# Handshake between the vector engine, the scatter DMAs and the reload in the path that sorts unsorted edges

A Trainium2 kernel in raw Bass, reviewed for correctness before it was run.

## The reference

~~~python
import numpy as np
import jax
import jax.numpy as jnp
def _softmax(x, axis=-1):
    return jax.nn.softmax(x, axis=axis)
def _gelu(x):
    return jax.nn.gelu(x, approximate=True)
def _silu(x):
    return jax.nn.silu(x)
def _sigmoid(x):
    return jax.nn.sigmoid(x)
def _layernorm(x, axis=-1, eps=1e-05):
    m = jnp.mean(x, axis=axis, keepdims=True)
    v = jnp.var(x, axis=axis, keepdims=True)
    return (x - m) / jnp.sqrt(v + eps)
def _scatter_add(tgt, idx, src, axis=0):
    return tgt.at[idx].add(src)
def _segment_sum(src, seg, n):
    return jax.ops.segment_sum(src, seg, n)
kernel_name = 'mk_gps_d1_gnn_r8_030bc3'
def setup_inputs(seed: int=0):
    np.random.seed(seed)
    _w = jnp.asarray
    def _rec_inputs():
        import jax
        import jax.numpy as jnp
        _gk = jax.random.key(seed)
        x = -0.0001126 + 1 * jax.random.normal(jax.random.fold_in(_gk, 1), (3750, 256), jnp.float32)
        src = jax.random.randint(jax.random.fold_in(_gk, 2), (60000,), 0, 3750, jnp.int32)
        dst = jax.random.randint(jax.random.fold_in(_gk, 3), (60000,), 0, 3750, jnp.int32)
        _o = jnp.argsort(dst, stable=True)
        src = src[_o]
        dst = dst[_o]
        edge_type_8 = jax.random.randint(jax.random.fold_in(_gk, 12), (60000,), 0, 8, jnp.int32)
        return (x, src, dst, edge_type_8)
    x, src, dst, edge_type_8 = _rec_inputs()
    def _L0_gnn_setup():
        import jax, jax.numpy as jnp
        import numpy as np
        N_NODES = 3750
        N_EDGES = 60000
        IN_FEAT = 256
        OUT_FEAT = 256
        N_RELS = 8
        N_HEADS = 4
        HEAD_DIM = OUT_FEAT // N_HEADS
        LEAKY_SLOPE = 0.2
        key = jax.random.key(seed)
        ks = jax.random.split(key, 8)
        inputs = jax.random.normal(ks[0], (N_NODES, IN_FEAT), dtype=jnp.float32)
        conv_weights = jax.random.normal(ks[1], (N_RELS, N_HEADS, IN_FEAT, HEAD_DIM), dtype=jnp.float32) * (1.0 / np.sqrt(IN_FEAT))
        attn_l = jax.random.normal(ks[2], (N_RELS, N_HEADS, HEAD_DIM), dtype=jnp.float32) * 0.1
        attn_r = jax.random.normal(ks[3], (N_RELS, N_HEADS, HEAD_DIM), dtype=jnp.float32) * 0.1
        h_bias = jax.random.normal(ks[4], (OUT_FEAT,), dtype=jnp.float32) * 0.02
        edge_src = jax.random.randint(ks[5], (N_EDGES,), 0, N_NODES, dtype=jnp.int32)
        edge_dst = jax.random.randint(ks[6], (N_EDGES,), 0, N_NODES, dtype=jnp.int32)
        edge_type = jax.random.randint(ks[7], (N_EDGES,), 0, N_RELS, dtype=jnp.int32)
        return {'inputs': inputs, 'conv_weights': conv_weights, 'attn_l': attn_l, 'attn_r': attn_r, 'h_bias': h_bias, 'edge_src': edge_src, 'edge_dst': edge_dst, 'edge_type': edge_type}
    _L0_gnn_all = _L0_gnn_setup()
    _L0_gnn_in = {k: v for k, v in _L0_gnn_all.items() if k in ('conv_weights', 'attn_l', 'attn_r', 'h_bias')}
    del _L0_gnn_all
    def _L0_mix_setup():
        import jax, jax.numpy as jnp
        import numpy as np
        MIDC = 256
        HEADS = 8
        HEADC = MIDC // HEADS
        EPS = 1e-05
        def _ln(x, gamma, beta):
            mu = jnp.mean(x, axis=-1, keepdims=True)
            var = jnp.var(x, axis=-1, keepdims=True)
            return (x - mu) * jax.lax.rsqrt(var + EPS) * gamma + beta
        key = jax.random.key(seed)
        ks = jax.random.split(key, 8)
        B, HW, C = (8, 512, MIDC)
        s = 1.0 / np.sqrt(C)
        return {'x': jax.random.normal(ks[0], (B, HW, C), jnp.float32), 'w_qkv': jax.random.normal(ks[1], (C, 3 * C), jnp.float32) * s, 'b_qkv': jnp.zeros((3 * C,), jnp.float32), 'kln_g': jnp.ones((HEADC,), jnp.float32), 'kln_b': jnp.zeros((HEADC,), jnp.float32), 'vln_g': jnp.ones((HEADC,), jnp.float32), 'vln_b': jnp.zeros((HEADC,), jnp.float32), 'w1': jax.random.normal(ks[2], (C, C), jnp.float32) * s, 'b1': jnp.zeros((C,), jnp.float32), 'w2': jax.random.normal(ks[3], (C, C), jnp.float32) * s, 'b2': jnp.zeros((C,), jnp.float32)}
    _L0_mix_all = _L0_mix_setup()
    _L0_mix_in = {k: v for k, v in _L0_mix_all.items() if k in ('w_qkv', 'b_qkv', 'kln_g', 'kln_b', 'vln_g', 'vln_b', 'w1', 'b1', 'w2', 'b2')}
    del _L0_mix_all
    def _L0_ffn_setup():
        import jax, jax.numpy as jnp
        import numpy as np
        B, S, D = (8, 512, 256)
        H = 4 * D
        CAPACITY = 0.5
        key = jax.random.key(seed)
        ks = jax.random.split(key, 6)
        x = jax.random.normal(ks[0], (B, S, D), dtype=jnp.float32)
        attention_mask = jnp.zeros((B, 1, 1, S), dtype=jnp.float32)
        wr = jax.random.normal(ks[1], (D, 1), dtype=jnp.float32) * 0.02
        br = jnp.zeros((1,), dtype=jnp.float32)
        w1 = jax.random.normal(ks[2], (D, H), dtype=jnp.float32) * 0.02
        b1 = jnp.zeros((H,), dtype=jnp.float32)
        w2 = jax.random.normal(ks[3], (H, D), dtype=jnp.float32) * 0.02
        b2 = jnp.zeros((D,), dtype=jnp.float32)
        return {'x': x, 'attention_mask': attention_mask, 'wr': wr, 'br': br, 'w1': w1, 'b1': b1, 'w2': w2, 'b2': b2}
    _L0_ffn_all = _L0_ffn_setup()
    _L0_ffn_in = {k: v for k, v in _L0_ffn_all.items() if k in ('attention_mask', 'wr', 'br', 'w1', 'b1', 'w2', 'b2')}
    del _L0_ffn_all
    return {'x': x, 'src': src, 'dst': dst, 'edge_type_8': edge_type_8, 'L0_gnn_conv_weights': _L0_gnn_in['conv_weights'], 'L0_gnn_attn_l': _L0_gnn_in['attn_l'], 'L0_gnn_attn_r': _L0_gnn_in['attn_r'], 'L0_gnn_h_bias': _L0_gnn_in['h_bias'], 'L0_mix_w_qkv': _L0_mix_in['w_qkv'], 'L0_mix_b_qkv': _L0_mix_in['b_qkv'], 'L0_mix_kln_g': _L0_mix_in['kln_g'], 'L0_mix_kln_b': _L0_mix_in['kln_b'], 'L0_mix_vln_g': _L0_mix_in['vln_g'], 'L0_mix_vln_b': _L0_mix_in['vln_b'], 'L0_mix_w1': _L0_mix_in['w1'], 'L0_mix_b1': _L0_mix_in['b1'], 'L0_mix_w2': _L0_mix_in['w2'], 'L0_mix_b2': _L0_mix_in['b2'], 'L0_ffn_attention_mask': _L0_ffn_in['attention_mask'], 'L0_ffn_wr': _L0_ffn_in['wr'], 'L0_ffn_br': _L0_ffn_in['br'], 'L0_ffn_w1': _L0_ffn_in['w1'], 'L0_ffn_b1': _L0_ffn_in['b1'], 'L0_ffn_w2': _L0_ffn_in['w2'], 'L0_ffn_b2': _L0_ffn_in['b2']}
def reference(x, src, dst, edge_type_8, L0_gnn_conv_weights, L0_gnn_attn_l, L0_gnn_attn_r, L0_gnn_h_bias, L0_mix_w_qkv, L0_mix_b_qkv, L0_mix_kln_g, L0_mix_kln_b, L0_mix_vln_g, L0_mix_vln_b, L0_mix_w1, L0_mix_b1, L0_mix_w2, L0_mix_b2, L0_ffn_attention_mask, L0_ffn_wr, L0_ffn_br, L0_ffn_w1, L0_ffn_b1, L0_ffn_w2, L0_ffn_b2):
    import jax
    import jax.numpy as jnp
    def _L0_gnn_ref(inputs, conv_weights, attn_l, attn_r, h_bias, edge_src, edge_dst, edge_type):
        import jax, jax.numpy as jnp
        import numpy as np
        N_NODES = 3750
        N_EDGES = 60000
        IN_FEAT = 256
        OUT_FEAT = 256
        N_RELS = 8
        N_HEADS = 4
        HEAD_DIM = OUT_FEAT // N_HEADS
        LEAKY_SLOPE = 0.2
        feat_all = jnp.einsum('ni,rhid->rnhd', inputs, conv_weights)
        feat_src_e = feat_all[edge_type, edge_src]
        feat_dst_e = feat_all[edge_type, edge_dst]
        el = jnp.sum(feat_src_e * attn_l[edge_type], axis=-1)
        er = jnp.sum(feat_dst_e * attn_r[edge_type], axis=-1)
        e = jax.nn.leaky_relu(el + er, negative_slope=LEAKY_SLOPE)
        m = jax.ops.segment_max(e, edge_dst, num_segments=N_NODES)
        ex = jnp.exp(e - m[edge_dst])
        denom = jax.ops.segment_sum(ex, edge_dst, num_segments=N_NODES)
        alpha = ex / denom[edge_dst]
        h = jax.ops.segment_sum(alpha[..., None] * feat_src_e, edge_dst, num_segments=N_NODES)
        h = h.reshape(N_NODES, OUT_FEAT) + h_bias
        return h
    def _L0_mix_ref(x, w_qkv, b_qkv, kln_g, kln_b, vln_g, vln_b, w1, b1, w2, b2):
        import jax, jax.numpy as jnp
        import numpy as np
        MIDC = 256
        HEADS = 8
        HEADC = MIDC // HEADS
        EPS = 1e-05
        def _ln(x, gamma, beta):
            mu = jnp.mean(x, axis=-1, keepdims=True)
            var = jnp.var(x, axis=-1, keepdims=True)
            return (x - mu) * jax.lax.rsqrt(var + EPS) * gamma + beta
        B, HW, C = x.shape
        bias = x
        qkv = (x @ w_qkv + b_qkv).reshape(B, HW, HEADS, 3 * HEADC)
        qkv = qkv.transpose(0, 2, 1, 3)
        q, k, v = jnp.split(qkv, 3, axis=-1)
        k = _ln(k, kln_g, kln_b)
        v = _ln(v, vln_g, vln_b)
        kv = jnp.einsum('bhnd,bhne->bhde', k, v) / HW
        out = jnp.einsum('bhnd,bhde->bhne', q, kv)
        out = out.transpose(0, 2, 1, 3).reshape(B, HW, C)
        ret = out + bias
        h = jax.nn.gelu(ret @ w1 + b1, approximate=False)
        return h @ w2 + b2 + bias
    def _L0_ffn_ref(x, attention_mask, wr, br, w1, b1, w2, b2):
        import jax, jax.numpy as jnp
        import numpy as np
        B, S, D = (8, 512, 256)
        H = 4 * D
        CAPACITY = 0.5
        b, s, d = x.shape
        weights = (jnp.einsum('bsd,do->bso', x, wr) + br)[..., 0]
        k = max(1, int(CAPACITY * s))
        kk = k - 1 if k > 1 else 1
        _, idx = jax.lax.top_k(weights, k)
        sel_idx = idx[:, :kk]
        sel = jnp.take_along_axis(x, sel_idx[:, :, None], axis=1)
        h = jax.nn.gelu(jnp.einsum('bkd,dh->bkh', sel, w1) + b1)
        y = jnp.einsum('bkh,hd->bkd', h, w2) + b2
        w_sel = jnp.take_along_axis(weights, sel_idx, axis=1)
        y = y * w_sel[..., None]
        batch_idx = jnp.arange(b)[:, None]
        processed = jnp.zeros_like(x).at[batch_idx, sel_idx].set(y)
        return processed + x
    xn = _layernorm(x, axis=-1)
    x = x + _L0_gnn_ref(xn, L0_gnn_conv_weights, L0_gnn_attn_l, L0_gnn_attn_r, L0_gnn_h_bias, src, dst, edge_type_8) + _L0_mix_ref(xn[None], L0_mix_w_qkv, L0_mix_b_qkv, L0_mix_kln_g, L0_mix_kln_b, L0_mix_vln_g, L0_mix_vln_b, L0_mix_w1, L0_mix_b1, L0_mix_w2, L0_mix_b2)[0]
    x = x + _L0_ffn_ref(_layernorm(x, axis=-1)[None], L0_ffn_attention_mask, L0_ffn_wr, L0_ffn_br, L0_ffn_w1, L0_ffn_b1, L0_ffn_w2, L0_ffn_b2)[0]
    return x
_drawn_inputs = setup_inputs
def setup_inputs(seed=0):
    import zlib
    import numpy as np
    out = dict(_drawn_inputs(seed))
    spreads = {'L0_mix_b_qkv': (0.0, 0.1),
     'L0_mix_kln_g': (1.0, 0.6),
     'L0_mix_kln_b': (0.0, 0.452),
     'L0_mix_vln_g': (1.0, 0.592),
     'L0_mix_vln_b': (0.0, 0.401),
     'L0_mix_b1': (0.0, 0.1),
     'L0_mix_b2': (0.0, 0.1),
     'L0_ffn_b1': (0.0, 0.8),
     'L0_ffn_b2': (0.0, 0.8)}
    factors = {'L0_gnn_h_bias': 6.274, 'L0_ffn_wr': 5.632, 'L0_ffn_w1': 6.19, 'L0_ffn_w2': 5.811}
    for name, (base, spread) in spreads.items():
        noise = np.random.default_rng([zlib.crc32(name.encode()), seed]).standard_normal(out[name].shape)
        drawn = base * np.exp(spread * noise) if base else spread * noise
        out[name] = jnp.asarray(drawn.astype(out[name].dtype))
    for name, factor in factors.items():
        out[name] = (out[name] * factor).astype(out[name].dtype)
    return out
~~~

## The kernel before

This version passed the check below.

Parts that the change does not touch are left out, as marked.

~~~python
from contextlib import ExitStack
import concourse.bass as bass
from concourse import mybir
F32 = mybir.dt.float32
BF16 = mybir.dt.bfloat16
I32 = mybir.dt.int32
ALU = mybir.AluOpType
ACT = mybir.ActivationFunctionType
AX = mybir.AxisListType
SUM = bass.bass_isa.ReduceOp.add
N, D = 3750, 256
P = 125
W = N // P
K = D // 128
R, H, HD = 8, 4, 64
HC = HD + 1
ROW = H * HC
E = 60000
J = 8
CH = P * J
NC = E // CH
PIECES = 3
U = 4
JV = 4
MH, MD = 8, 32
F = 4 * D
FC = F // 128
BLK = 3
NB = W // BLK
BN = BLK * P
AHEAD = 4
TOPK = N // 2 - 1
EPS = 1e-5
NEG = -1e30
PARTS = ((0, 112), (112, P))
DIGIT = 4
CANDS = 1 << DIGIT
ROUNDS = 32 // DIGIT
# ... lines 39 to 55 left out
def graph_layer(nc, a, out):
    with ExitStack() as ctx:
        def sb(name, shape, dt=F32):
            return ctx.enter_context(nc.sbuf_tensor(name, shape, dt))
        def sem(name):
            return ctx.enter_context(nc.semaphore(name))
        table = nc.dram_tensor("feature_table", (N * R, ROW), F32).ap()
        dst_ends = nc.dram_tensor("dst_of_chunks", (2, NC), I32).ap()
        attended = nc.dram_tensor("attended", (N + P, ROW), F32).ap()
        er_table = nc.dram_tensor("dst_scores", (N + P, PIECES * R * H), BF16).ap()
        dst_pad = nc.dram_tensor("dst_padded", (1, E + 2), I32).ap()
        sort_key = nc.dram_tensor("sort_key", (1, E), F32).ap()
        sorted_src, sorted_typ = (nc.dram_tensor(name, (1, E + 2), I32).ap() for name in ("sorted_src", "sorted_typ"))
# ... lines 69 to 137 left out
        for i in range(4):
            pair = ctx.enter_context(nc.psum_tensor(f"bank{2 * i}", [128, 2, 512], F32))
# ... lines 140 to 242 left out
        edge_staged = sem("edge_staged")
        edge_scattered = sem("edge_scattered")
        sorted_ends_copied = sem("sorted_ends_copied")
        sorted_loaded = sem("sorted_loaded")
# ... lines 247 to 367 left out
        def settle(eng):
            eng.sem_inc(settled, 1)
        def chunks(eng, body, windows=False):
            known = []
            def load(c):
                return eng.value_load(hi[0:1, bass.ds(c, 1)], min_val=0, max_val=W - 1)
            def chunk(c, n, u):
                if not windows:
                    return body(c, n, u)
                later = []
                body(c, n, u, known[-5:], lambda: later.append(load(c + 3)))
                known.extend(later)
            if windows:
                known += [None, None, load(0), load(1), load(2)]
            for u in range(U):
                chunk(u, 0, u)
            kept = [eng.alloc_register(f"window{k}_{eng.engine.name}") for k in range(5)] if windows else []
            for reg, value in zip(kept, known[-5:]):
                eng.reg_mov(reg, value)
            with eng.Fori(1, NC // U - 1) as n:
                known = [eng.snap(reg, min_val=0, max_val=W - 1) for reg in kept]
                for u in range(U):
                    chunk(n * U + u, n, u)
                for reg, value in zip(kept, known[-5:]):
                    eng.reg_mov(reg, value)
            known = [eng.snap(reg, min_val=0, max_val=W - 1) for reg in kept]
            for u in range(U):
                chunk(NC - U + u, NC // U - 1, u)
            return known[-5:]
        def second_half(eng, norm, hidden, rows, between=None):
            norm(0, 0)
            hidden(0, 0)
            norm(1, 1)
            def pair(i, last=False):
                hidden(2 * i + 1, 1)
                if not last:
                    norm(2 * i + 2, 0)
                rows(2 * i, 0)
                if last and between:
                    between()
                if not last:
                    norm(2 * i + 3, 1)
                    hidden(2 * i + 2, 0)
                rows(2 * i + 1, 1)
            pair(0)
            with eng.Fori(1, NB // 2 - 2) as i:
                pair(i)
            pair(NB // 2 - 2)
            pair(NB // 2 - 1, last=True)
        def within(eng, reg, value, most):
            eng.reg_mov(reg, value)
            return eng.snap(reg, min_val=0, max_val=most)
        def further(eng, lo, up, body):
            with eng.If(lo < up):
                with eng.Fori(lo + 1, up + 1) as w:
                    body(w)
        @block.sync
        def _(sp):
            sp.dma_start(dram(dst_pad, 1, [[N, 16], [1, N]]), dram(a["dst"], 0, [[N, 16], [1, N]])).then_inc(dst_copied, 16)
            sp.wait_ge(consts_ready, 1)
            for at in (0, E + 1):
                sp.dma_start(dst_pad[0:1, at:at + 1], sentinel[:, :]).then_inc(dst_copied, 16)
            sp.wait_ge(attn_loaded[1], 16)
            sp.wait_ge(dst_copied, 48)
            def load_edges(src, typ, at, ends_copied, loaded):
                sp.dma_start(dst10[0:P], dram(dst_pad, 0, [[J, P], [CH, NC], [1, J + 2]])).then_inc(loaded, 16)
                for i, end in enumerate((1, CH)):
                    sp.dma_start(dst_ends[i:i + 1, :], dram(dst_pad, end, [[0, 1], [CH, NC]]), allow_slow_non_contiguous=True)\
                      .then_inc(ends_copied, 16)
                for ap, to in ((src, src_t), (typ, typ_t)):
                    sp.dma_start(to[0:P], dram(ap, at, [[J, P], [CH, NC], [1, J]])).then_inc(loaded, 16)
                sp.wait_ge(ends_copied, 32)
                sp.dma_start(ends[0:P], dram(dst_ends, 0, [[0, P], [1, 2 * NC]])).then_inc(loaded, 16)
            load_edges(a["src"], a["edge_type_8"], 0, first_copied, edges_loaded)
            sp.dma_start(w1m[:, :, :], a["L0_mix_w1"].rearrange("(k p) n -> p k n", p=128)).then_inc(mixw_loaded, 16)
            sp.dma_start(w2m[:, :, :], a["L0_mix_w2"].rearrange("(k p) n -> p k n", p=128)).then_inc(mixw_loaded, 16)
            for h in range(MH):
                sp.dma_start(bq[h % 4 * MD:(h % 4 + 1) * MD, h // 4:h // 4 + 1],
                             dram(a["L0_mix_b_qkv"], h * 3 * MD, [[1, MD], [1, 1]])).then_inc(mixw_loaded, 16)
            for to, name, n in ((b1m, "L0_mix_b1", K), (b1f, "L0_ffn_b1", FC)):
                for k in range(n):
                    sp.dma_start(to[:, k:k + 1], dram(a[name], k * 128, [[1, 128], [1, 1]])).then_inc(mixw_loaded, 16)
            sp.wait_ge(descents_ready, 1)
            sp.dma_start(descents_row[:, :], descents[0:P, :], allow_slow_non_contiguous=True).then_inc(descents_loaded, 16)
            sp.wait_ge(unsorted_ready, 1)
            settle(sp)
            with sp.If(sp.value_load(unsorted[0:1, 0:1], min_val=0, max_val=1) > 0):
                sp.wait_ge(keys_ready, 1)
                sp.dma_start(dram(sort_key, 0, [[J, P], [CH, NC], [1, J]]), key[0:P]).then_inc(keys_written, 16)
                sp.wait_ge(keys_written, 16)
                with sp.Fori(0, NC) as piece:
                    sp.wait_ge(key_row_used, piece + 1)
                    settle(sp)
                    sp.dma_start(key_row, dram(sort_key, piece * CH, [[0, 128], [1, CH]])).then_inc(key_row_loaded, 16)
                sp.wait_ge(edge_scattered, 16 * 3 * J * NC + 1)
                load_edges(sorted_src, sorted_typ, 1, sorted_ends_copied, sorted_loaded)
            sp.wait_ge(zeros_ready, 1)
            sp.dma_start(attended.rearrange("(p i) c -> p i c", p=P),
                         summed[0][0:P].unsqueeze(1).to_broadcast([P, (N + P) // P, ROW])).then_inc(zeroed, 16)
            sp.dma_start(er_table[N:N + P, :], summed[0][0:P, 0:PIECES * R * H // 2].bitcast(BF16)).then_inc(zeroed, 16)
            def write_table(i):
                for u in range(2):
                    t = 2 * i + u
                    sp.wait_ge(feat_even_out, 2 * t + 2)
                    sp.wait_ge(feat_odd_out, 2 * t + 2)
                    for p0, p1 in PARTS:
                        sp.dma_start(
                            table[bass.ds(t * P * R + p0 * R, (p1 - p0) * R), :].rearrange("(p r) c -> p r c", r=R),
                            stage[u][p0:p1]).then_inc(table_written[u], 16)
                    sp.wait_ge(er_split, t + 1)
                    sp.dma_start(er_table[bass.ds(t * P, P), :], er_out_row[0:P, u].rearrange("p q r -> p (q r)"))\
                      .then_inc(er_written[u], 16)
            with sp.Fori(0, W // 2) as i:
                write_table(i)
            sp.wait_ge(feat_even_done, 2 * W)
            sp.wait_ge(feat_odd_done, 2 * W)
            sp.wait_ge(er_done, W)
            sp.dma_start(w1f, a["L0_ffn_w1"].rearrange("(k p) f -> p k f", p=128)).then_inc(ffnw_loaded, 16)
            sp.dma_start(w2f, a["L0_ffn_w2"].rearrange("(f p) n -> p f n", p=128)).then_inc(ffnw_loaded, 16)
            sp.wait_ge(consts_ready, 2)
            sp.dma_start(bias_rows[:, 1, :], dram(a["L0_ffn_wr"], 0, [[0, 128], [1, D]])).then_inc(wr_loaded, 16)
            sp.dma_start(br[:, :], dram(a["L0_ffn_br"], 0, [[0, 128], [1, 1]])).then_inc(wr_loaded, 16)
            sp.wait_ge(mix_added, W)
            sp.wait_ge(masks_ready, 1)
            sp.wait_ge(zeroed, 32)
            for u in range(2):
                sp.wait_ge(er_written[u], 16 * (W // 2))
            spare_sp = sp.alloc_register("spare_sp")
            def first_of(c):
                return sp.value_load(first_node[0:1, bass.ds(c, 1)], min_val=0, max_val=N - 1)
            def spans_of(c):
                return (sp.value_load(hi[0:1, bass.ds(c + i, 1)], min_val=0, max_val=W - 1) for i in range(2))
            def load_chunk(c, u):
                node0 = first_of(c)
                wait(sp, scores_done, c - 1)
                settle(sp)
                sp.dma_start(dst_row[u % 2], dram(dst_pad, c * CH + 1, [[0, 128], [1, CH]]))\
                  .then_inc(dst_row_loaded[u % 2], 16)
                sp.dma_start(er_now[0:P, u % 2].rearrange("p q r -> p (q r)"), er_table[bass.ds(node0, P), :])\
                  .then_inc(er_now_loaded[u % 2], 16)
            def load_further(c):
                lo, up = spans_of(c)
                def load_span(w):
                    at = within(sp, spare_sp, first_of(c) + (w - lo) * P, N - 1)
                    sp.wait_ge(er_further, w)
                    settle(sp)
                    sp.dma_start(er_far[0:P].rearrange("p q r -> p (q r)"),
                                 er_table[bass.ds(at, P), :])\
                      .then_inc(er_far_loaded, 16)
                further(sp, lo, up, load_span)
            def store_first(c, u, lo):
                node0 = first_of(c)
                sp.wait_ge(kept_first, c + 1)
                if not isinstance(c, int) or c >= 1:
                    sp.wait_ge(sums_written, 16 * (c + lo))
                settle(sp)
                sp.dma_start(attended[bass.ds(node0, P), :], summed[u % 2][0:P]).then_inc(sums_written, 16)
            def store(c, u):
                lo, up = spans_of(c)
                with sp.If(lo >= up):
                    store_first(c, u, lo)
            def store_long(c, u):
                lo, up = spans_of(c)
                with sp.If(lo < up):
                    store_first(c, u, lo)
                    with sp.Fori(lo + 1, up + 1) as w:
                        at = within(sp, spare_sp, first_of(c) + (w - lo) * P, N - 1)
                        sp.wait_ge(kept_further, w + 1)
                        settle(sp)
                        sp.wait_ge(sums_written, 16 * (c + w))
                        settle(sp)
                        sp.dma_start(attended[bass.ds(at, P), :],
                                     summed[u % 2][0:P]).then_inc(sums_written, 16)
            def chunk_sp(c, n, u):
                load_chunk(c, u)
                if not isinstance(c, int) or c >= U:
                    store(c - U, u)
                if not isinstance(c, int) or c >= U - 1:
                    store_long(c - U + 1, (u + 1) % U)
                load_further(c)
            chunks(sp, chunk_sp)
            for u in range(U):
                store(NC - U + u, u)
                if u + 1 < U:
                    store_long(NC - U + u + 1, u + 1)
            all_further = sp.value_load(hi[0:1, NC:NC + 1], min_val=0, max_val=W - 1)
            sp.wait_ge(sums_written, 16 * (all_further + NC))
            for g, (w0, w1) in enumerate(((0, 2 * BLK), (2 * BLK, W))):
                for p0, p1 in PARTS:
                    sp.dma_start(acc[p0:p1, w0:w1, :],
                                 attended[0:N, :].rearrange("(w p) c -> p w c", p=P)[p0:p1, w0:w1, :])\
                      .then_inc(sums_loaded[g], 16)
            with sp.Fori(0, NB) as b:
                sp.wait_ge(rows_done, b * BLK + BLK)
                for p0, p1 in PARTS:
# ... lines 563 to 566 left out
        def _(pool):
# ... lines 568 to 583 left out
            own(g.affine_select(out=upto[:, :], in_=upto[:, :], compare_op=ALU.is_ge, fill=0.0,
                                base=0, pattern=[[1, 128]], channel_multiplier=-1))
            g.sem_inc(idents_ready, 1)
            pool.wait_ge(attn_loaded[1], 16)
            for k in range(K):
# ... lines 589 to 595 left out
            def window_pair(i):
                for u in range(2):
# ... lines 598 to 609 left out
                    own(g.tensor_tensor(kv_s[0:P, u, :], kv_s[0:P, u, :], bet[0:P, :], ALU.add))
                    g.sem_inc(kv_scaled, 1)
            window_pair(0)
            pool.wait_ge(unsorted_ready, 1)
            settle(pool)
            with pool.If(pool.value_load(unsorted[0:1, 0:1], min_val=0, max_val=1) > 0):
                g.iota(place_row, [[1, CH]], base=0, channel_multiplier=0, allow_small_or_imprecise_dtypes=True)
                g.iota(place_col, [[1, J]], base=0, channel_multiplier=J, allow_small_or_imprecise_dtypes=True)\
                 .then_inc(places_ready, 1)
                with pool.Fori(0, NC) as c:
                    pool.wait_ge(edge_staged, c + 1)
                    settle(pool)
                    for j in range(J):
                        for q, to in enumerate((dst_pad, sorted_src, sorted_typ)):
                            g.indirect_dma_start(dram(to, 0, [[1, E + 2], [1, 1]]),
                                                 bass.IndirectOffsetOnAxis(ap=edge_now[0:P, 0, j:j + 1], axis=0),
                                                 edge_now[0:P, 1 + q, j:j + 1], None).then_inc(edge_scattered, 16)
            with pool.Fori(1, W // 2) as i:
                window_pair(i)
            for u in range(2):
# ... lines 630 to 640 left out
            def add_y(b):
                for i in range(BLK):
# ... lines 643 to 646 left out
                    g.tensor_tensor(rows, rows, xn_t[0:P, i, :], ALU.add).then_inc(y_added, 1)
            with pool.Fori(0, NB) as b:
                add_y(b)
            with pool.Fori(0, ROUNDS + 1) as r:
                pool.wait_ge(counted, r + 1)
                settle(pool)
                g.partition_all_reduce(total[:, :], count[:, :], 128, SUM).then_inc(totalled, 1)
            with pool.Fori(0, W) as t:
                pool.wait_ge(ffn_z_out, t + 1)
                settle(pool)
# ... lines 657 to 659 left out
        def _(act):
# ... lines 661 to 722 left out
            window_pair_act(0)
            with act.Fori(1, W // 2 - 2) as i:
                window_pair_act(i)
            window_pair_act(W // 2 - 2, stats=False)
# ... lines 727 to 745 left out
            for u in range(2):
                mix_hidden(u, u)
            with act.Fori(1, NB // 2) as i:
                for u in range(2):
                    mix_hidden(2 * i + u, u)
            act.sem_inc(kept_further, 1)
            act.wait_ge(zeroed, 32)
            def copy_pens(c, n, u):
# ... lines 754 to 764 left out
            def keep_long(c, u, lo, up):
                with act.If(lo < up):
                    keep_first(c, u, lo)
                    with act.Fori(lo + 1, up + 1) as w:
                        act.wait_ge(sum_further, w + 1)
                        act.wait_ge(sums_written, 16 * (c + w))
# ... lines 771 to 828 left out
        def _(pe):
# ... lines 830 to 886 left out
            window_pair_pe(0)
            with pe.Fori(1, W // 2 - 1) as i:
                window_pair_pe(i)
            window_pair_pe(W // 2 - 1, last=True)
# ... lines 891 to 936 left out
            mix_pair(0)
            with pe.Fori(1, NB // 2 - 1) as i:
                mix_pair(i)
            mix_pair(NB // 2 - 1, last=True)
            pe.wait_ge(masks_ready, 1)
            pe.wait_ge(mix_added, W)
            pe.sem_inc(er_further, 1)
            pe.sem_inc(sum_further, 1)
            def sum_er(c, n, u, lo, up):
                v = u % 2
# ... lines 947 to 1068 left out
        def _(dve):
# ... lines 1070 to 1077 left out
            def row_stats(k, t, n):
# ... lines 1079 to 1085 left out
                stat_own(v_.tensor_copy(mv[0:P, bass.ds(t, n), :], mv2[0:P, 0:n, :]))
                dve.sem_inc(var_ready, 1)
            def invert_std(k, t, n):
                dve.wait_ge(std_ready, k + 1)
# ... lines 1090 to 1120 left out
            own(ins)
            for k in range(K):
                for i in range(2):
                    ins = v_.scalar_tensor_tensor(
                        wkv[:, k, i * D:(i + 1) * D].rearrange("p (h d) -> p h d", d=MD),
                        var16[:, k, :].rearrange("p (h s) -> p h s", s=2)[:, :, i].unsqueeze(2).to_broadcast([128, MH, MD]),
                        -1.0 / MD, heads[:, k, :, 1 + i, :], ALU.mult, ALU.add)
            own(ins)
            bheads = brow.rearrange("p (h s d) -> p h s d", s=3, d=MD)
            own(v_.tensor_reduce(var16[0:1, 0, :].rearrange("p (h s) -> p h s", s=2), bheads[:, :, 1:3, :], AX.X, ALU.add))
            for i in range(2):
                ins = v_.scalar_tensor_tensor(
                    bkv[:, i * D:(i + 1) * D].rearrange("p (h d) -> p h d", d=MD),
                    var16[0:1, 0, :].rearrange("p (h s) -> p h s", s=2)[:, :, i].unsqueeze(2).to_broadcast([1, MH, MD]),
                    -1.0 / MD, bheads[:, :, 1 + i, :], ALU.mult, ALU.add)
            own(ins)
            fold_src(1)
            dve.sem_inc(src_folded, 1)
            v_.memset(summed[0][0:P], 0.0)
            v_.memset(summed[1][0:P], 0.0).then_inc(zeros_ready, 1)
            er_own = Steps(dve, er_step, settle)
            def window_pair_dve(i, last=False, stats=True):
                for u in range(2):
                    t = 2 * i + u
                    wait(dve, table_written[u], 32 * i)
                    for q in range(2):
                        dve.wait_ge(feat_odd_done, 2 * t + q + 1)
                        v_.tensor_copy(stage[u][0:P, 4 * q + 2:4 * q + 4, :], feat_ps[1][0:P]).then_inc(feat_odd_out, 1)
                    if isinstance(t, int) and t == 0:
                        fold_dst()
                    if u == 0 and not last and not (isinstance(i, int) and i == 0):
                        invert_std(i, 2 * i + 2, 2)
                    if not last:
                        normalise(t + 2, u)
                    if stats and u == 0:
                        row_stats(i + 1, 2 * i + AHEAD, 2)
                    dve.wait_ge(er_done, t + 1)
                    v_.tensor_copy(er_row[0:P, 0, :], banks[u][0:P, 256:256 + R * H]).then_inc(er_out, 1)
                    dve.wait_ge(er_out, t + 1)
                    wait(dve, er_written[u], 16 * i)
                    er_own.at(4 * t)
                    for q in range(PIECES - 1):
                        er_own(v_.tensor_copy(er_out_row[0:P, u, q, :], er_row[0:P, q, :]))
                        er_own(v_.tensor_tensor(er_row[0:P, q + 1, :], er_row[0:P, q, :], er_out_row[0:P, u, q, :], ALU.subtract))
                    v_.tensor_copy(er_out_row[0:P, u, PIECES - 1, :], er_row[0:P, PIECES - 1, :]).then_inc(er_split, 1)
                    dve.wait_ge(sq_ready, t + 1)
                    v_.tensor_reduce(var16[0:P, 0, :], sq[0:P].rearrange("p (q d) -> p q d", d=MD), AX.X, ALU.add)\
                      .then_inc(kvar_ready, 1)
                    dve.wait_ge(kstd_ready, t + 1)
                    v_.reciprocal(var16[0:P, 1, :], var16[0:P, 1, :]).then_inc(krstd_ready, 1)
                    dve.wait_ge(krstd_ready, t + 1)
                    wait(dve, kv_summed, t)
                    v_.tensor_tensor(kv_s[0:P, u, :].rearrange("p (q d) -> p q d", d=MD),
                                     banks[6][0:P, :].rearrange("p (q d) -> p q d", d=MD),
                                     var16[0:P, 1, :].unsqueeze(2).to_broadcast([P, 2 * MH, MD]), ALU.mult)\
                      .then_inc(kv_normed, 1)
            def count_places():
                step = Steps(dve, sort_step, settle)
                step(v_.scalar_tensor_tensor(key[0:P], dst10[0:P, :, 1:J + 1], float(1 << 6), iota[0:P, 0:NC].unsqueeze(2)
                                             .to_broadcast([P, NC, J]), ALU.mult, ALU.add))
                dve.sem_inc(keys_ready, 1)
                dve.sem_inc(key_row_used, 1)
                step(v_.memset(rank[0:P], 1.0))
                dve.wait_ge(places_ready, 1)
                whole, tied = 3 * 2, 5 * 4
                with dve.Fori(0, NC) as piece:
                    dve.wait_ge(key_row_loaded, 16 * (piece + 1))
                    settle(dve)
                    before = 2 + piece * (NC * whole + tied)
                    def count(c, j0, n, flags):
                        step(v_.tensor_reduce(fewer[0:P, 0:n], flags, AX.X, ALU.add))
                        at = rank[0:P, bass.ds(c, 1), j0:j0 + n].rearrange("p c j -> p (c j)")
                        step(v_.tensor_tensor(at, at, fewer[0:P, 0:n], ALU.add))
                    def against(flags, row, column, n, op):
                        step(v_.tensor_tensor(flags, row[0:P].unsqueeze(1).to_broadcast([P, n, CH]),
                                              column.unsqueeze(2).to_broadcast([P, n, CH]), op))
                    with dve.Fori(0, NC) as c:
                        step.at(before + c * whole)
                        for j0 in (0, 4):
                            against(less[0:P], key_row, key[0:P, bass.ds(c, 1), j0:j0 + 4].rearrange("p c j -> p (c j)"), 4, ALU.is_lt)
                            count(c, j0, 4, less[0:P])
                    step.at(before + NC * whole)
                    for j0 in range(0, J, 2):
                        same_key, earlier = less[0:P, 0:2], less[0:P, 2:4]
                        against(same_key, key_row, key[0:P, bass.ds(piece, 1), j0:j0 + 2].rearrange("p c j -> p (c j)"), 2, ALU.is_equal)
                        against(earlier, place_row, place_col[0:P, j0:j0 + 2], 2, ALU.is_lt)
                        step(v_.tensor_tensor(same_key, same_key, earlier, ALU.mult))
                        count(piece, j0, 2, same_key)
                    dve.sem_inc(key_row_used, 1)
                step.at(2 + NC * (NC * whole + tied))
                dve.sem_inc(edge_scattered, 1)
                with dve.Fori(0, NC) as c:
                    dve.wait_ge(edge_scattered, 16 * 3 * J * c + 1)
                    settle(dve)
                    for q, of in enumerate((rank, dst10[:, :, 1:J + 1], src_t, typ_t)):
                        ins = v_.tensor_copy(edge_now[0:P, q, :], of[0:P, bass.ds(c, 1), :].rearrange("p c j -> p (c j)"))
                    ins.then_inc(edge_staged, 1)
                dve.wait_ge(sorted_loaded, 64)
            def sort_edges():
                dve.wait_ge(edges_loaded, 64)
                own(v_.tensor_tensor(descent[0:P], dst10[0:P, :, 0:J], dst10[0:P, :, 1:J + 1], ALU.is_gt))
                v_.tensor_reduce(descents[0:P, :], descent[0:P], AX.XY, ALU.max).then_inc(descents_ready, 1)
                v_.memset(penF[0:P], NEG)
                v_.memset(penB[0:P], NEG)
                dve.wait_ge(descents_loaded, 16)
                own(v_.tensor_reduce(unsorted_f[:, :], descents_row[:, :], AX.X, ALU.max))
                v_.tensor_copy(unsorted[:, :], unsorted_f[:, :]).then_inc(unsorted_ready, 1)
                dve.wait_ge(unsorted_ready, 1)
                settle(dve)
                with dve.If(dve.value_load(unsorted[0:1, 0:1], min_val=0, max_val=1) > 0):
                    count_places()
                v_.scalar_tensor_tensor(row_idx[0:P], src_t[0:P], float(R), typ_t[0:P], ALU.mult, ALU.add).then_inc(idx_ready, 1)
                own(v_.tensor_copy(dstf[0:P], dst10[0:P]))
                v_.tensor_copy(first_node[:, :], ends[0:1, 0:NC])
                own(v_.tensor_copy(endsf[0:P], ends[0:P]))
            def prepare_edges():
                own(v_.tensor_tensor(pen[0:P], dstf[0:P, :, 1:J + 2], dstf[0:P, :, 0:J + 1], ALU.is_equal))
                own(v_.tensor_scalar(pen[0:P], pen[0:P], -1.0, -NEG, ALU.add, ALU.mult))
                v_.tensor_copy(penF[0:P, :, :, 1:J], pen[0:P, :, 1:J].unsqueeze(2).to_broadcast([P, NC, H, J - 1]))
                for j in range(1, J):
                    v_.tensor_copy(penB[0:P, :, :, j], pen[0:P, :, J - j].unsqueeze(2).to_broadcast([P, NC, H]))
                v_.tensor_copy(penA[0:P, :, 0], pen[0:P, :, 0])
                own(v_.tensor_copy(penZ[0:P, :, J - 1], pen[0:P, :, J]))
                for j in range(1, J):
                    v_.tensor_tensor(penA[0:P, :, j], penA[0:P, :, j - 1], pen[0:P, :, j], ALU.min)
                    own(v_.tensor_tensor(penZ[0:P, :, J - 1 - j], penZ[0:P, :, J - j], pen[0:P, :, J - j], ALU.min))
                v_.tensor_copy(pen0[0:P], penA[0:P, :, J - 1].unsqueeze(2).to_broadcast([P, NC, H]))
                own(v_.tensor_copy(pen1[0:P], penZ[0:P, :, 0].unsqueeze(2).to_broadcast([P, NC, H])))
                own(v_.tensor_tensor(rel_hot[0:P].rearrange("p c j r -> p (c j) r"),
                                     typ_t[0:P].rearrange("p c j -> p (c j)").unsqueeze(2).to_broadcast([P, NC * J, R]),
                                     iota[0:P, 0:R].unsqueeze(1).to_broadcast([P, NC * J, R]), ALU.is_equal))
                first, last = endsf[0:P, 0:NC], endsf[0:P, NC:2 * NC]
                own(v_.tensor_tensor(spread[0:P], last, first, ALU.subtract))
                own(v_.tensor_tensor(hi_cmp[0:P], spread[0:P].unsqueeze(2).to_broadcast([P, NC, W]),
                                     wbase[0:P, :].unsqueeze(1).to_broadcast([P, NC, W]), ALU.is_ge))
                own(v_.tensor_reduce(lastrow[0:P, 1:], hi_cmp[0:P], AX.X, ALU.add))
                own(v_.tensor_scalar(lastrow[0:P, 1:], lastrow[0:P, 1:], -1.0, None, ALU.add))
                v_.memset(hi_f[0:P, 0:1], 0.0)
                own(v_.tensor_tensor_scan(hi_f[0:P, 1:NC + 1], ones[0:P, 0:NC], lastrow[0:P, 1:], 0.0, ALU.mult, ALU.add))
                v_.tensor_copy(hi_f[0:P, NC + 1:], hi_f[0:P, NC:NC + 1].to_broadcast([P, 3]))
                own(v_.scalar_tensor_tensor(lastrow[0:P, 1:], lastrow[0:P, 1:], -float(P), spread[0:P], ALU.mult, ALU.add))
                v_.memset(same[0:P, 0:1], 0.0)
                v_.memset(lastrow[0:P, 0:1], -1.0)
                own(v_.tensor_tensor(same[0:P, 1:NC], endsf[0:P, 1:NC], endsf[0:P, NC:2 * NC - 1], ALU.is_equal))
                own(v_.scalar_tensor_tensor(rowhot[0:P, :], lastrow[0:P, 0:NC], pcolf[0:P, :], same[0:P, 0:NC],
                                            ALU.is_equal, ALU.mult))
                v_.tensor_scalar(node[0:P, :], first, pcolf[0:P, :], None, ALU.add)
                v_.tensor_tensor(dloc[0:P], dstf[0:P, :, 1:J + 1], first.unsqueeze(2).to_broadcast([P, NC, J]), ALU.subtract)
                own(v_.tensor_copy(hi[:, :], hi_f[0:1, :]))
                dve.sem_inc(masks_ready, 1)
            dve.wait_ge(x_loaded[1], 32)
            window_pair_dve(0)
            sort_edges()
            prepare_edges()
            dve.wait_ge(x_loaded[2], 32)
            with dve.Fori(1, W // 2 - 2) as i:
                window_pair_dve(i)
            window_pair_dve(W // 2 - 2, stats=False)
            window_pair_dve(W // 2 - 1, last=True, stats=False)
            dve.wait_ge(kv_summed, W + 1)
            v_.tensor_tensor(kvd, banks[7][:, 0:D].rearrange("p (k n) -> p k n", k=K),
                             headmask[:, :].unsqueeze(1).to_broadcast([128, K, 128]), ALU.mult).then_inc(fold_ready, 1)
            dve.wait_ge(fold_mm, 1)
            own(v_.tensor_copy(mixT, banks[0].rearrange("p (k n) -> p k n", k=K)))
            v_.tensor_copy(cvec, banks[1][:, 0:K]).then_inc(fold_ready, 1)
            for hb in range(K):
                diag = mixT[:, hb, hb * 128:(hb + 1) * 128]
                ins = v_.tensor_tensor(diag, diag, ident[:, :], ALU.add)
            ins.then_inc(fold_ready, 1)
            dve.wait_ge(fold_mm, 2)
            v_.tensor_copy(weff, banks[2].rearrange("p (k n) -> p k n", k=K))
            v_.tensor_tensor(beff[:, :], banks[3][:, 0:K], b1m[:, :], ALU.add).then_inc(fold_ready, 1)
            def mix_add(b, u):
                for i in range(BLK):
                    t = b * BLK + i
                    dve.wait_ge(mix_out, t + 1)
                    rows = x_sb[0:P, bass.ds(t, 1), :].rearrange("p w d -> p (w d)")
                    v_.tensor_tensor(rows, rows, banks[4 + (u * BLK + i) % 2][0:P, 0:D], ALU.add).then_inc(mix_added, 1)
            dve.wait_ge(xn_added, W)
            with dve.Fori(0, NB // 2) as i:
                for u in range(2):
                    mix_add(2 * i + u, u)
            spread_own = Steps(dve, spread_step)
            spare_dve = dve.alloc_register("spare_dve")
            def spread_dst(c, n, u, lo, up):
                edges = dst_row[u % 2][0:P].rearrange("n (p j) -> n j p", j=J)
                dve.wait_ge(dst_row_loaded[u % 2], 16 * (n * (U // 2) + u // 2 + 1))
                wait(dve, er_first, c)
# ... lines 1309 to 1426 left out
            def join(b, u):
# ... lines 1428 to 1441 left out
                x2_own(ins)
                dve.sem_inc(x2_var, 1)
            def norm_y(b, u):
                dve.wait_ge(x2_std, b + 1)
# ... lines 1446 to 1463 left out
            dve.wait_ge(sums_loaded[1], 32)
            with dve.Fori(1, NB // 2) as i:
                join(2 * i, 0)
                norm_y(2 * i - 1, 1)
# ... lines 1468 to 1506 left out
            dve.wait_ge(y_added, W)
            with dve.Fori(0, W) as t:
                dve.wait_ge(ffn_z_bias, t + 1)
                rows = acc[0:P, bass.ds(t, 1), 0:D].rearrange("p w d -> p (w d)")
# ... lines 1511 to 1513 left out
_INS = ("x", "src", "dst", "edge_type_8", "L0_gnn_conv_weights", "L0_gnn_attn_l", "L0_gnn_attn_r", "L0_gnn_h_bias",
# ... lines 1515 to 1517 left out
def kernel(**inputs):
    import concourse.bacc as bacc
    import numpy as np
    from concourse.bass_utils import run_bass_kernel_spmd
    nc = bacc.Bacc("TRN2", target_bir_lowering=False, num_devices=1)
    arrays = {name: np.ascontiguousarray(inputs[name]) for name in _INS}
    handles = {name: nc.dram_tensor(name, array.shape, mybir.dt.from_np(array.dtype), kind="ExternalInput").ap()
               for name, array in arrays.items()}
    out = nc.dram_tensor("out", (N, D), F32, kind="ExternalOutput").ap()
# ... lines 1527 to 1530 left out
~~~

## The change

When the edges do not arrive sorted by destination, the vector engine ranks them, stages one chunk of ranks and payloads at a time in `edge_now`, and the Pool queue scatters that chunk to DRAM. The change leaves `edge_scattered` to the scatter DMAs alone, so that it starts at zero and every wait on it is a whole number of DMA completions. The first chunk, which has no earlier scatter to wait for, is staged before the loop through a helper `stage_edges`. The loop covers chunks 1 to `NC - 1`, and the sync engine waits for the exact total before it reloads the sorted edges.

~~~diff
--- before.py
+++ after.py
@@ -458,9 +458,9 @@
                 with sp.Fori(0, NC) as piece:
                     sp.wait_ge(key_row_used, piece + 1)
                     settle(sp)
                     sp.dma_start(key_row, dram(sort_key, piece * CH, [[0, 128], [1, CH]])).then_inc(key_row_loaded, 16)
-                sp.wait_ge(edge_scattered, 16 * 3 * J * NC + 1)
+                sp.wait_ge(edge_scattered, 16 * 3 * J * NC)
                 load_edges(sorted_src, sorted_typ, 1, sorted_ends_copied, sorted_loaded)
             sp.wait_ge(zeros_ready, 1)
             sp.dma_start(attended.rearrange("(p i) c -> p i c", p=P),
                          summed[0][0:P].unsqueeze(1).to_broadcast([P, (N + P) // P, ROW])).then_inc(zeroed, 16)
@@ -1207,15 +1207,17 @@
                         step(v_.tensor_tensor(same_key, same_key, earlier, ALU.mult))
                         count(piece, j0, 2, same_key)
                     dve.sem_inc(key_row_used, 1)
                 step.at(2 + NC * (NC * whole + tied))
-                dve.sem_inc(edge_scattered, 1)
-                with dve.Fori(0, NC) as c:
-                    dve.wait_ge(edge_scattered, 16 * 3 * J * c + 1)
-                    settle(dve)
+                def stage_edges(c):
                     for q, of in enumerate((rank, dst10[:, :, 1:J + 1], src_t, typ_t)):
                         ins = v_.tensor_copy(edge_now[0:P, q, :], of[0:P, bass.ds(c, 1), :].rearrange("p c j -> p (c j)"))
                     ins.then_inc(edge_staged, 1)
+                stage_edges(0)
+                with dve.Fori(1, NC) as c:
+                    dve.wait_ge(edge_scattered, 16 * 3 * J * c)
+                    settle(dve)
+                    stage_edges(c)
                 dve.wait_ge(sorted_loaded, 64)
             def sort_edges():
                 dve.wait_ge(edges_loaded, 64)
                 own(v_.tensor_tensor(descent[0:P], dst10[0:P, :, 0:J], dst10[0:P, :, 1:J + 1], ALU.is_gt))
~~~

## The check

The check is the build for the chip, then a run in the instruction-level simulator with its race detector on. The run must end, and the outputs must be finite and agree with the reference within bounds. The ways it can end:

A. it passes
B. a data race: two accesses to the same memory (SBUF, PSUM or DRAM) that nothing orders, a PSUM bank conflict among them
C. a semaphore race: a wait that different increments can meet, or an increment or clear that is not ordered with a wait and can change what the wait sees
D. deadlock or hang: instructions wait on each other for ever, whether the build finds the cycle, the simulator stops, or the run times out
E. NaN or inf turns up in an output or on the way
F. wrong values: finite, but they differ from the reference by more than the check allows
G. a read of memory that was never written or still holds another tile's data, or an access out of bounds
H. the build refuses the kernel: no space, an operand or instruction that the hardware rules do not allow, or a check of the builder such as low-precision accumulation
I. the chip stops the program with an error

## The review, before the run

The constants are `P = 125`, `J = 8`, `CH = 1000` and `NC = 60`. Every changed line sits inside a branch on `unsorted`. The inputs sort `dst` with `argsort`, so `descent` is all zero and the branches on sync, Pool and vector are all skipped. On those inputs only the build sees the change. The branch is still traced below as if it were taken.

**Counts on `edge_scattered`.** Pool issues `J` times three DMAs per chunk, each with `.then_inc(edge_scattered, 16)`. That is 384 per chunk and 23040 over 60 chunks. The old seed `dve.sem_inc(edge_scattered, 1)` is gone, and both visible waits lose their `+ 1`.
- In the loop, `dve.wait_ge(edge_scattered, 16 * 3 * J * c)` asks for 384 at c = 1 and 22656 at c = 59. Each value is exactly what chunks 0 to c-1 deliver.
- Sync waits for `16 * 3 * J * NC`, which is 23040, the full total.

No threshold can be met by a mixture of increments. Pool issues chunk c only after `edge_staged >= c + 1`, and the vector engine raises that only after all of chunk c-1 has landed. The DMA page of the Trainium skill asks for a dedicated semaphore that is zero at its first DMA use and is waited on in multiples of 16. The new form meets that, and the old one did not.

**Counts on `edge_staged`.** There is one increment from `stage_edges(0)` and 59 from the loop, 60 in all. Pool waits for `c + 1` with c from 0 to 59. The first increment depends on no scatter, so no cycle of waits arises.

**`edge_now`.** The vector engine writes it and Pool's DMAs read it as both offsets and data. Chunk 0 has no earlier scatter reader. Chunk c is written after the loop wait, when every DMA of chunk c-1 is complete. The increment is on the last of four copies in one in-order queue, as before.

**`rank` before the peeled copies.** The old wait for 1 was met by the vector engine's own increment, so it gave no cross-engine ordering. The last write to `rank` is `step(v_.tensor_tensor(at, at, fewer[0:P, 0:n], ALU.add))`. `step` receives an instruction that has already been emitted, and code such as `dve.sem_inc(keys_ready, 1)` directly after a `step` relies on it waiting for completion. `rank` and any scratch that `edge_now` might share are therefore settled when the piece loop ends. Every `key_row` load has been waited for by then too.

**`dst10`, `src_t`, `typ_t`.** Sync overwrites them in the second `load_edges`. The chain is vector copies, `edge_staged`, scatter DMAs, `edge_scattered` at 23040, then sync. Removing the seed drops no link. The sorted DRAM arrays are read only after all scatters have landed.

**`dst_pad`.** The first reads finish before `dve.wait_ge(edges_loaded, 64)`, because sync waits for `ends_copied` before it issues the last of those four loads. Pool's scatter into it comes later through `edge_staged`. Ranks begin at 1, so both sentinels survive.

**Build.** `bass.ds(c, 1)` now also receives the Python integer 0. Other code already does this, for example `load(0)` in `chunks` and `mv[0:P, bass.ds(t, n), :]` from static window pairs. The rearrange `"p c j -> p (c j)"` merges a dimension of size 1, the same shape the register form gave. `Fori(1, NC)` has the same form as other loops, and no register is added. The helper's names `c`, `q`, `of` and `ins` are all local, and the four staged tensors keep their shapes and dtypes.

**Least trusted place.** The peeled `stage_edges(0)` has no `settle` or wait of its own and leans entirely on the wait inside the last `step`. Another wait on `edge_scattered` in an omitted part would also matter, but the shown Pool, sync and vector branches are complete for this path and nothing else would need it.

Chances: A 95%, B 1%, C 1%, D 1%, E 0%, F 0.5%, G 0.5%, H 1%, I 0%.
Forecast: A

## The result

The version passed the check.

## Which parts matter

Each of these was run through the same check:

- the change without its part at lines 462 to 462 (from `sp.wait_ge(edge_scattered, 16 * 3 * J * NC + 1)`) of the kernel before: passed the check
- the change without its part at lines 1218 to 1218 (from `dve.wait_ge(sorted_loaded, 64)`) of the kernel before: passed the check

## Why

The version passes because the check's inputs never enter the changed code. `setup_inputs` reorders the edges with `_o = jnp.argsort(dst, stable=True)`. The kernel computes `descent` with `ALU.is_gt` on neighbouring destinations, and for sorted edges that should be zero throughout. Sync, Pool and the vector engine each guard their share of the sort with an `If` on `unsorted[0:1, 0:1]`, so all three skip it.

The runs with a part left out decide this.

- **Line 462 left out.** Sync keeps `sp.wait_ge(edge_scattered, 16 * 3 * J * NC + 1)`, which is 23041, while the vector engine's seed is gone. Pool's 60 chunks of 24 DMAs, each adding 16, reach only 23040. If the branch were taken, sync would never reload the edges, and the vector engine would stay at `dve.wait_ge(sorted_loaded, 64)`. That run passed.
- **The insertion before line 1218 left out.** `stage_edges` is defined but never called, so nothing raises `edge_staged`. Pool's `pool.wait_ge(edge_staged, c + 1)` could not be met in its first trip. That run passed too.

Both variants would hang in the branch. Their passes show that the branch is not executed, and that no step of the check objects to waits that cannot be met inside a skipped branch. What the pass does show for the full change is that it builds: a Python 0 in `bass.ds(c, 1)` and the loop `Fori(1, NC)` are accepted, and the rest of the kernel still gives the right output.

By reading alone, the handshake also holds when the branch is taken (not run):

- **`edge_scattered`.** In the lines shown only Pool's scatters raise it, 384 per chunk. `dve.wait_ge(edge_scattered, 16 * 3 * J * c)` asks for 384 at c = 1 and 22656 at c = 59, and sync asks for 23040. Pool cannot issue chunk c before the vector engine has seen all of chunk c-1 land, so no threshold can be met by increments of a later chunk.
- **`edge_staged`.** One increment comes from `stage_edges(0)` and 59 from the loop. That meets Pool's waits from 1 to 60.
- **`edge_now`.** Chunk 0 follows no scatter. Every later chunk is written after the loop wait. Calling `stage_edges(0)` while keeping `Fori(0, NC)` would break this: trip 0 would wait for 0 and rewrite the buffer under Pool's first scatters, and `edge_staged` would end at 61 (not run).
- **`rank`.** The removed wait for 1 was met by the vector engine's own `sem_inc`, so it ordered nothing between engines. Chunk 0 of `rank` is last written in the trip c = 0 of the last piece. After that come 59 × 6 + 20 = 374 further steps before the peeled copies.

The evidence does not settle whether the sort works on unsorted edges, before or after the change. The body of `Steps` and the storage behind `edge_now` are left out above, so it is not shown that the peeled copies need no wait of their own. Whether one semaphore can count to 23040 is also not shown by any run.

## On a chip

On sorted edges a chip run should skip the same branch, so it would leave the changed handshake as untested as the simulator pass does; this rests on the code and on the two runs with a part left out. On unsorted edges the scatters, the reload and a count up to 23040 would execute, and no run shown covers them. The DMA page of the Trainium skill supports the form of the waits, whole multiples of 16 on a semaphore used by DMAs alone, but not this particular sequence.

## The review in hindsight

The forecast was right, and the deciding step was "On those inputs only the build sees the change." The two runs with a part left out bear it out, since both would hang if the branch were entered.

The review still traced the branch as if taken. Its counts, 384 per chunk, 23040 in all and 60 stagings, agree with the lines shown.

One argument was looser than it needed to be. For `stage_edges(0)` the review leaned "entirely on the wait inside the last `step`", whose class is left out above. The copies of `rank` read only chunk 0, and its last write lies 374 steps earlier, by `whole, tied = 3 * 2, 5 * 4` and the loop bounds. For `rank`, the peeled copy therefore does not hang on that final step alone, though it still leans on the waits inside the steps: that of the step that wrote chunk 0, or of any later one. Reliance on the wait of the final step alone remains only for scratch that might share storage with `edge_now`.

The review did not remark that a count of 23040 is itself unproven by a run that skips the branch.

## What to carry to other kernels

When a change sits under a runtime condition, first work out whether the check's inputs take that branch. In raw Bass, a pass, and even a pass with a needed part removed, says nothing about the handshake inside a branch that is skipped. Still count every increment against every wait by hand, including the first trip and the final total, as though the branch ran. When a seed is removed from a DMA semaphore, check whether the seed carried an order that something else must now supply, then find every threshold that included it and lower them together, so that each is a whole multiple of 16 as the DMA page of the Trainium skill asks.
